# A change to a kernel

A Trainium2 kernel in raw Bass. Each change is traced through the code before it is run; then its result is given, and at the end why.

## The inputs

From the reference program:

~~~python
kernel_name = 'mk_xattn_seq_d1_seqx_r2_9f31bb'
~~~

The reference program's inputs, by name, type and shape:

~~~text
x: float32 [16, 512, 512]
ctx_1024: float32 [16, 512, 512]
L0_xattn_wq: float32 [512, 512]
L0_xattn_wk: float32 [512, 512]
L0_xattn_wv: float32 [512, 512]
L0_xattn_bq: float32 [512]
L0_xattn_bk: float32 [512]
L0_xattn_bv: float32 [512]
L0_xattn_wo: float32 [512, 512]
L0_xattn_bo: float32 [512]
L0_xattn_ln1_g: float32 [512]
L0_xattn_ln1_b: float32 [512]
L0_xattn_ln2_g: float32 [512]
L0_xattn_ln2_b: float32 [512]
L0_xattn_w1: float32 [512, 2048]
L0_xattn_b1: float32 [2048]
L0_xattn_w2: float32 [2048, 512]
L0_xattn_b2: float32 [512]
~~~

## The kernel

This version passes the check below. Parts that the changes do not touch are left out, as marked.

~~~python
from contextlib import ExitStack
import concourse.bass as bass
from concourse import mybir
from concourse.alu_op_type import AluOpType as ALU
ACT = mybir.ActivationFunctionType
F32 = mybir.dt.float32
F32R = mybir.dt.float32r
BF16 = mybir.dt.bfloat16
P = 128
EPS = 1e-5
MASKED = 3.0e38
HEADS = 16
BANKS_S = 2
BANKS_D = 3
SLOTS_S = 4
LAG = 3
POS = [0, 1, 3, 2]
def tile_of(k):
    if k < 4:
        return 0, k, (0, 1)
    return 1, (k - 4) // 2, (2 + (k - 4) % 2,)
ACT_MOVES = [(5, 9, 11), (5, 9, 11), (3, 5, 7, 9, 11), (5, 9, 11)]
def act_moves(n):
    g, k = divmod(n, 12)
    return k in ACT_MOVES[g % 4]
ATTENTION_AT = {
    "wq_hi": 0, "wq_lo": 8192, "xnT_hi": 16384, "xnT_lo": 24576, "wk_hi": 32768, "wk_lo": 40960, "cT_hi": 49152,
    "cT_lo": 57344, "wv_hi": 65536, "wv_lo": 73728, "c_raw": 81920, "st_hi": 86016, "st_lo": 90112, "stack": 94208,
    "pT": 126976, "sm": 147456, "v_sb": 155648, "oT_hi": 163840, "oT_lo": 172032, "wo_hi": 180224, "wo_lo": 188416,
    "xt": 196608, "rT": 204800, "bo_row": 206848, "mask": 208896, "vec": 209920, "bqs": 210048, "mins": 210080,
    "sums": 210208, "recips": 210336, "stats": 210464, "mv": 210560, "ve": 210592, "rstd": 210624, "wq_scale": 210656,
    "ident": 210944, "nhalf": 211456}
FEED_AT = {
    "w1_hi": 0, "w1_lo": 28672, "g": 57344, "xn": 73728, "hT": 81920, "b_hi": 90112, "b_lo": 104448, "a_hi": 118784,
    "s_sums": 126976, "spare": 131072, "xr": 135168, "b2_row": 143360, "w2_hi": 145408, "w2_lo": 174080, "a_lo": 202752,
    "vecb": 211520, "statsb": 211648, "mvb": 211744, "veb": 211776, "rstdb": 211808}
def stage_a(nc, x, ctxT, wq, wk, wv, wo, vecs, bo, x1, feed_args):
    B, S, D = x.shape
    HD = D // HEADS
    KT = D // P
    QT = S // P
    NG = HEADS // 4
    TG = 12
# ... lines 44 to 67 stand in the diff
                done = 0
                for k, n in at.items():
                    steps[TG * g + k].append((job, done, done + n))
                    done += n
                assert done == COUNT[job[0]]
        return steps
    assert B > 2
    with ExitStack() as ctx:
        base = -(-nc.sbuf_base // 64) * 64
        def sb(name, shape, dt=F32):
            return nc.alloc_sbuf_tensor_at(name, shape, dt, offset=base + ATTENTION_AT[name])
        def pb(name):
            return ctx.enter_context(nc.psum_tensor(name, [P, 512], F32))
        def sem(name):
            return ctx.enter_context(nc.semaphore(name))
# ... lines 83 to 85 left out
        bqs = sb("bqs", [P, NG])
        wq_scale = sb("wq_scale", [P, KT])
        bo_row = sb("bo_row", [P, D])
        xt = sb("xt", [P, QT, D])
# ... lines 90 to 98 left out
        sm = sb("sm", [P, SLOTS_S, 512])
        pT = sb("pT", [P, 4, 1280])
        rT = sb("rT", [P, 512])
        oT_hi = sb("oT_hi", [P, NG, S], F32R)
        oT_lo = sb("oT_lo", [P, NG, S], F32R)
        mask = sb("mask", [P, 512], BF16)
        ident = sb("ident", [P, P])
        mins = sb("mins", [P, 2, 16])
        sums = sb("sums", [P, 2, 16])
        recips = sb("recips", [P, 2, 16])
# ... lines 109 to 114 left out
        raw = [pT_flat[:, 0:KT * D], pT_flat[:, KT * D:2 * KT * D], sm[:].rearrange("p t n -> p (t n)"),
               pT_flat[:, 0:KT * D]]
        assert SLOTS_S * 512 == KT * D
        bvx = rT[:].rearrange("p (t m) -> p t m", t=KT)
        bank_s = [pb(f"bank_s{i}") for i in range(BANKS_S)]
        bank_t = [pb(f"bank_t{i}") for i in range(2)]
        bank_v = pb("bank_v")
        bank_d = [pb(f"bank_d{i}") for i in range(BANKS_D)]
        vec_in, bo_in = sem("vec_in"), sem("bo_in")
        raw_in = [sem(f"raw_in{i}") for i in range(4)]
        x_in = [sem(f"x_in{t}") for t in range(4)]
        res_in, stored = sem("res_in"), sem("stored")
        c_in = [sem(f"c_in{i}") for i in range(2)]
        stacked = sem("stacked")
        carriers = sem("carriers")
        ready = sem("ready")
        consts, bias_mm, scaled, w_hi_done, w_lo_done, wo_lo_done, bvx_ok, bias_ok = (
            sem(n) for n in ("consts", "bias_mm", "scaled", "w_hi_done", "w_lo_done", "wo_lo_done", "bvx_ok", "bias_ok"))
# ... lines 133 to 140 stand in the diff
        bn_ok, mv_ok, ve_ok, rstd_ok, xn_ok, c_hi_ok, c_done, res_ok = (
            sem(n) for n in ("bn_ok", "mv_ok", "ve_ok", "rstd_ok", "xn_ok", "c_hi_ok", "c_done", "res_ok"))
        def jobs_of(steps):
            order, finished, ends = [], [], {}
            for n, slot in enumerate(steps):
                for job, first, last in slot:
                    if first == 0:
                        order.append((job, n // TG))
                    if last == COUNT[job[0]]:
                        finished.append((job, n // TG))
                    ends[job, n // TG] = n
            return order, finished, ends
        class Iteration:
            def __init__(self, b, start, steps, per_batch=0, first=False, last=False, tail=False):
                self.b, self.start, self.steps, self.per_batch = b, start, steps, per_batch
                self.first, self.last, self.tail = first, last, tail
                self.order, self.finished, self.ends = jobs_of(steps)
            def place(self, job, g):
                if g < 0:
                    return {"V0a": -1}[job]
                return self.order.index((job, g))
            def bank(self, job, g):
                return (self.start + self.place(job, g)) % BANKS_D
            def done(self, job, g):
                return self.b * self.per_batch + (self.start + self.finished.index((job, g)) + 1)
            def bank_wait(self, job, g):
                return self.b * (self.per_batch // BANKS_D) + ((self.start + self.place(job, g)) // BANKS_D + 1)
            def bank_read(self, job, g):
                return self.b * (self.per_batch // BANKS_D) + ((self.start + self.place(job, g)) // BANKS_D + 2)
# ... lines 170 to 173 left out
        pro = Iteration(0, 0, [[(job, 0, COUNT[job[0]])] for job in PRO], first=True)
# ... lines 175 to 178 left out
        def over_batches(eng, body):
            body(Iteration(0, len(PRO), first_plan, first=True))
            with eng.Fori(1, B - 1) as b:
# ... lines 182 to 187 left out
        last_it = Iteration(B - 1, mid_start + (B - 2) * PER, last_plan, last=True)
        tail_it = Iteration(B, last_it.start + count(last_plan), beside([TAIL], False, False), tail=True)
        banks = [bank_v, bank_d[tail_it.bank("O3", 0)], bank_d[tail_it.bank("O1", 0)], bank_d[tail_it.bank("O2", 0)],
                 bank_s[0], bank_s[1], bank_t[0], bank_t[1]]
        def bank_taken(t):
            return d_free[tail_it.bank(f"O{t}", 0)], tail_it.bank_read(f"O{t}", 0)
        feed_sync, feed_tensor, feed_vector, feed_scalar, feed_gpsimd = stage_b(
            nc, base, sem, banks, ident, nhalf, bank_taken, (stored, 64 * B + 16), x1, *feed_args)
        block = ctx.enter_context(nc.Block())
        @block.sync
        def _(sp):
# ... lines 199 to 202 left out
            def load_c(m, fb):
                sp.dma_start(c_raw[:, fb % 2, :], one(c_v, m)[:, fb, :]).then_inc(c_in[fb % 2], 16)
            def stack_parts(it, w, job, g, par, G):
                def copy(part, src):
                    sp.dma_start(stack[32 * part:32 * part + 32, par, w, :, :].bitcast(F32),
                                 src[:, w, :].bitcast(F32)).then_inc(stacked, 16)
                sp.wait_ge(qk_hi, G * 2 + (w + 1))
                for part in ((0, 1), (0, 2))[w]:
                    copy(part, st_hi)
                sp.wait_ge(d_free[it.bank(job, g)], it.bank_read(job, g))
                copy(2 - w, st_lo)
            sp.sem_inc(stored, 16)
            sp.dma_start(vec[:], vecs).then_inc(vec_in, 16)
            def load_x(m, t):
                sp.dma_start(xt[:, t, :], one(x_v, m)[:, t, :]).then_inc(x_in[t], 16)
# ... lines 218 to 227 left out
            sp.dma_start(bo_row[:], bo.partition_broadcast(P)).then_inc(bo_in, 16)
# ... lines 229 to 235 left out
            for w, job in enumerate(("Q0", "K0")):
                stack_parts(pro, w, job, 0, 0, 0)
            def stacks(it, g):
                if g > 0:
                    sp.wait_ge(scored, it.b * TB + TG * g)
                    sp.sem_inc(carriers, 1)
                elif not it.first:
                    sp.wait_ge(scored, it.b * TB)
                    sp.sem_inc(carriers, 1)
                for w, name in enumerate("QK"):
                    stack_parts(it, w, f"{name}{(g + 1) % NG}", g, (g + 1) % 2, it.b * NG + (g + 1))
            def store(it, t):
                g = 0 if it.tail or t == 0 else 1
                sp.wait_ge(d_free[it.bank(f"O{t}", g)], it.bank_read(f"O{t}", g))
                sp.dma_start(one(x1_v, it.b - 1)[:, t, :], xt[:, t, :]).then_inc(stored, 16)
            def body(it):
                b = it.b
                if it.tail:
                    sp.wait_ge(pv_done, B * (2 * NG) + 2)
# ... lines 255 to 258 left out
                if not it.last:
# ... lines 260 to 262 left out
                for g in range(2):
                    stacks(it, g)
                    if it.first and g == 0:
                        sp.wait_ge(dense, pro.done("X3", 0))
                    for t in ((0,), (1, 2, 3))[g]:
# ... lines 268 to 270 left out
                        if not it.last:
                            load_x(b + 1, t)
                stacks(it, 2)
                if not it.last:
# ... lines 275 to 278 left out
                    sp.wait_ge(dense, it.done("X3", 2))
                sp.dma_start(xt[:], one(x_v, b)).then_inc(res_in, 16)
                if not it.last:
                    stacks(it, 3)
                else:
                    sp.wait_ge(dense, it.done("V1b", 2))
                    feed_first()
            over_batches(sp, body)
            sp.wait_ge(stored, 64 * B + 16)
            feed_main()
        @block.tensor
        def _(pe):
            feed_begin, feed_transposes, feed_main = feed_tensor(pe)
            def split_product(out, lh, ll, rh, rl, first, last):
                pe.matmul(out, lh, rh, start=first, stop=False)
                pe.matmul(out, lh, rl, start=False, stop=False)
                return pe.matmul(out, ll, rh, start=False, stop=last)
            def dense_step(it, job, g, i, j):
                kind, bank = job[0], bank_d[it.bank(job, g)]
                if i == 0:
                    pe.wait_ge(d_free[it.bank(job, g)], it.bank_wait(job, g))
                if kind == "X":
                    t, m = int(job[1]), (0 if it is pro else it.b + 1)
                    pe.wait_ge(xn_ok, m * QT + (t + 1))
                    for f in range(KT):
                        mm = pe.transpose(bank[:, P * f:P * f + P], xt[:, t, P * f:P * f + P], ident[:])
                elif kind == "B":
                    pe.wait_ge(bvx_ok, 1)
                    pe.wait_ge(raw_in[3], 16)
# ... lines 308 to 318 stand in the diff
                        pe.wait_ge(wo_lo_done, 1)
                    if i == 0 and job == "O0":
                        pe.wait_ge(oT_done, it.b * NG + 1)
                    if i == 0 and job == "Q0":
                        for m in range(QT - BANKS_D, QT):
                            x, xg = f"X{m}", 0 if it is pro else 2
                            pe.wait_ge(d_free[it.bank(x, xg)], it.bank_read(x, xg))
                    for n in range(i, j):
                        tile, at = divmod(n, 12)
                        kt, part = divmod(at, 3)
                        if job == "K0" and part == 0:
                            pe.wait_ge(c_done, (0 if it is pro else it.b * 4 + 4) + (kt + 1))
                        if kind == "V":
                            kt, tile = n // 6, n // 3 % 2
                        cols, out = slice(P * t, P * t + P), bank[:]
                        if kind == "Q":
                            left, right, rows = w_of[0], xnT, slice(0, S)
                        elif kind == "K":
                            left, right, rows = w_of[1], cT, slice(0, S)
                        elif kind == "V":
                            left, right = cT, w_of[2]
                            cols = slice(P * (2 * t + tile), P * (2 * t + tile) + P)
                            rows = slice(HALF * "ab".index(job[2]), HALF * "ab".index(job[2]) + HALF)
                            out = bank[:, HALF * tile:HALF * tile + HALF]
                        else:
                            left, right, rows = oT, w_of[3], slice(0, D)
                            cols = slice(P * POS[t], P * POS[t] + P)
                        if kind == "V":
                            mm = pe.matmul(out, left[part // 2][:, kt, cols], right[part % 2][:, kt, rows],
                                           start=(n == 0), stop=(n >= 18), skip_group_check=True)
                            if job == "V1b" and n % 6 == 5 and n < 23:
                                mm.then_inc(c_used, 1)
                        else:
                            mm = pe.matmul(out, left[part // 2][:, kt, cols], right[part % 2][:, kt, rows],
                                           start=(at == 0), stop=(at == 11))
                if j == COUNT[kind]:
                    mm.then_inc(dense, 1)
            def score(it, n):
                g, k = divmod(n, TG)
                _, r, qts = tile_of(k)
                if k == 0:
                    pe.wait_ge(stacked, it.b * (96 * NG) + 96 * (g + 1))
                pe.wait_ge(masked, it.b * TB + (n + 1))
                off = 0
                for qt in qts:
                    w = P * (qt + 1)
                    mm = pe.matmul(bank_s[n % BANKS_S][:, off:off + w], stack[0:96, g % 2, 0, r, P * qt:P * qt + P],
                                   stack[0:96, g % 2, 1, r, 0:w], start=True, stop=True)
                    off += w
                mm.then_inc(scored, 1)
# ... lines 369 to 375 stand in the diff
                mm.then_inc(transposed, 1)
            def pv(it, g, pair):
                last_tile = TG * g + (3 if pair == 0 else 11)
# ... lines 379 to 385 stand in the diff
                    pe.wait_ge(d_free[it.bank(name, at)], it.bank_read(name, at))
                if pair == 0:
                    parts = [(0, 0, 256, 0), (1, 256, 128, 128)]
                else:
                    parts = [(0, 384, 256, 256), (1, 640, 256, 256), (2, 896, 256, 256), (3, 1152, 128, 256)]
                for j, at, w, to in parts:
                    for r in range(4):
                        h = 4 * (g % NG) + r
                        mm = pe.matmul(bank_v[32 * r:32 * r + 32, to:to + w], v_sb[:, j, HD * h:HD * h + HD],
                                       pT[:, r, at:at + w], start=(j == 0), stop=(j == len(parts) - 1),
                                       skip_group_check=True)
                mm.then_inc(pv_done, 1)
# ... lines 398 to 400 left out
            pe.sem_inc(transposed, SLOTS_S)
            pe.sem_inc(pv_done, 2)
            pe.wait_ge(vec_in, 16)
            pe.wait_ge(raw_in[0], 16)
            for g in range(NG):
                for kt in range(KT):
                    mm = pe.matmul(bank_s[0][:, g:g + 1], raw[0][:, D * kt + P * g:D * kt + P * g + P],
                                   vec[:, 1, kt:kt + 1], start=(kt == 0), stop=(kt == KT - 1))
            mm.then_inc(bias_mm, 1)
            pe.wait_ge(consts, 1)
            for job in PRO:
                if job == "Q0":
                    pe.wait_ge(w_lo_done, KT)
                if job == "K0":
                    pe.wait_ge(w_lo_done, KT + 1)
                if job == "V0a":
                    pe.wait_ge(w_lo_done, KT + 2)
                dense_step(pro, job, 0, 0, COUNT[job[0]])
            def body(it):
                for n, steps in enumerate(it.steps):
                    g, k = divmod(n, TG)
                    if it.tail and k == FEED_X_AT:
                        pe.wait_ge(masked, B * TB + BANKS_S)
                        for i in range(2):
                            pe.wait_ge(moved[i], B * (TB // 2) + 1)
                        feed_transposes()
                    if not it.tail:
                        score(it, n)
                    for job, i, j in steps:
                        dense_step(it, job, g, i, j)
                    if k == PV1_AT and not (it.first and g == 0):
                        pv(it, g - 1, 1)
                    if k == PV0_AT and not it.tail:
                        pv(it, g, 0)
# ... lines 435 to 441 stand in the diff
            pair, r, qts = tile_of(k)
            eng.wait_ge(transposed, it.b * TB + (n + 1 + SLOTS_S))
            eng.wait_ge(pv_done, it.b * (2 * NG) + (2 * g + pair + 1))
            bank = bank_t[n % 2]
            if pair == 0:
                out, src = pT[:, r, 0:384], bank[:, 0:384]
            else:
                qt = qts[0]
                first = 0 if qt == 3 else P
                out = pT[:, r, 384:1280].rearrange("p (c q) -> p c q", q=P)[:, first // P::2, :]
                src = bank[:, 0:P * (qt + 1)].rearrange("p (c q) -> p c q", q=P)
            copy(out, src).then_inc(moved[n % 2], 1)
        @block.vector
        def _(dve):
# ... lines 456 to 458 left out
            def layer_norm_stats(m, t):
                dve.wait_ge(x_in[t], m * 16 + 16)
                V.bn_stats(stats[:, t, :], xt[:, t, :]).then_inc(bn_ok, 1)
                if t < QT - 1:
                    return
                for t in range(QT):
                    dve.wait_ge(bn_ok, m * QT + (t + 1))
                    dve.sem_inc(carriers, 1)
                    V.bn_aggr(mv[:, t, :], stats[:, t, :]).then_inc(mv_ok, 1)
                dve.wait_ge(mv_ok, m * QT + QT)
                V.tensor_scalar(ve[:], mv[:, :, 1], EPS, None, ALU.add).then_inc(ve_ok, 1)
            def normalise(m, t):
                if t == 0:
                    dve.wait_ge(rstd_ok, m + 1)
                V.tensor_scalar(xt[:, t, :], xt[:, t, :], mv[:, t, 0:1], rstd[:, t:t + 1],
                                ALU.subtract, ALU.mult).then_inc(xn_ok, 1)
            def x_low(it, job, g, m):
                t = int(job[1])
                dve.wait_ge(x_hi, m * QT + (t + 1))
                cols = slice(P * t, P * t + P)
                V.tensor_tensor(xnT_lo[:, :, cols], bank_d[it.bank(job, g)][:].rearrange("p (f c) -> p f c", f=KT),
                                xnT_hi[:, :, cols].bitcast(F32), ALU.subtract).then_inc(d_free[it.bank(job, g)], 1)
            def qk_low(it, job, g, G):
# ... lines 482 to 484 left out
                V.scalar_tensor_tensor(st_lo[:, w, :], bank_d[bank][:], bias, st_hi[:, w, :].bitcast(F32),
                                       ALU.add, ALU.subtract).then_inc(d_free[bank], 1)
            def mask_and_max(it, n):
                g, k = divmod(n, TG)
                _, r, qts = tile_of(k)
                dve.wait_ge(scored, it.b * TB + (n + 1))
                dve.wait_ge(transposed, it.b * TB + (n + 1))
                dve.sem_inc(carriers, 1)
                off = 0
                for qt in qts:
                    w = P * (qt + 1)
                    c = 4 * POS[qt] + r
                    op = V.tensor_tensor_reduce(sm[:, n % SLOTS_S, off:off + w], bank_s[n % BANKS_S][:, off:off + w],
                                                mask[:, 512 - w:512], 1.0, 0.0, ALU.add, ALU.min,
# ... lines 499 to 510 stand in the diff
                dve.sem_inc(d_free[i], 1)
            dve.wait_ge(vec_in, 16)
            V.tensor_copy(bvx, vec[:, 4, :].unsqueeze(2).to_broadcast([P, KT, P])).then_inc(bvx_ok, 1)
            V.tensor_scalar(wq_scale[:], vec[:, 0, :], -SCALE, None, ALU.mult).then_inc(scaled, 1)
            def wq_low(kt):
                dve.wait_ge(w_hi_done, kt + 1)
                V.scalar_tensor_tensor(w_lo[0][:, kt, :], raw[0][:, D * kt:D * kt + D], wq_scale[:, kt:kt + 1],
                                       w_hi[0][:, kt, :].bitcast(F32), ALU.mult, ALU.subtract).then_inc(w_lo_done, 1)
            for t in range(QT):
                layer_norm_stats(0, t)
# ... lines 521 to 526 left out
            def weight_low(i, done):
                dve.wait_ge(w_hi_done, KT + i)
                V.tensor_tensor(w_lo[i][:].rearrange("p t n -> p (t n)"), raw[i],
                                w_hi[i][:].rearrange("p t n -> p (t n)").bitcast(F32),
                                ALU.subtract).then_inc(done, 1)
            for t in range(QT):
                x_low(pro, f"X{t}", 0, 0)
            dve.wait_ge(bias_mm, 1)
            V.tensor_tensor(bqs[:], bank_s[0][:, 0:NG], vec[:, 2, :], ALU.add).then_inc(bias_ok, 1)
            dve.wait_ge(bias_ok, 1)
            V.tensor_scalar(bqs[:], bqs[:], -SCALE, None, ALU.mult).then_inc(scaled, 1)
            weight_low(1, w_lo_done)
            dve.wait_ge(scaled, 2)
            qk_low(pro, "Q0", 0, 0)
            weight_low(2, w_lo_done)
            qk_low(pro, "K0", 0, 0)
            dve.wait_ge(dense, pro.done("B", 0))
            dve.wait_ge(bo_in, 16)
            V.tensor_tensor(bo_row[:], bank_d[pro.bank("B", 0)][:], bo_row[:],
                            ALU.add).then_inc(d_free[pro.bank("B", 0)], 1)
            weight_low(3, wo_lo_done)
            dve.wait_ge(consts, 2)
            def body(it):
                for n in range(len(it.steps) + it.tail):
                    g, k = divmod(n, TG)
                    if (n > LAG and not it.tail or n <= LAG and not it.first) and not act_moves(n - LAG - 1):
# ... lines 553 to 567 stand in the diff
                        for t in range(QT):
                            feed_normalise(0, t)
                        feed_w1(0, 0, 0)
                    if it.tail and n == 6:
                        feed_w1(0, 0, 1)
                    if it.tail and n == 7:
                        feed_w1(0, 0, 2)
                        feed_w1(0, 0, 3)
                    if it.tail and n == 8:
                        feed_h_low(0, "B11")
                        feed_h_sum(0, "T1")
                        feed_h_sum(0, "T3")
                    if it.tail and n == 9:
# ... lines 581 to 584 left out
                    if it.tail and n == 10:
# ... lines 586 to 588 left out
                    if it.tail and n == 11:
                        feed_w1(1, 1, 1)
                        feed_w1(1, 1, 2)
                    if not it.last and not it.tail:
# ... lines 593 to 598 left out
                    for job, jg in it.ended(n - 1):
                        if job[0] in "QK":
                            qk_low(it, job, jg, it.b * NG + (jg + 1))
                    for job, jg in it.ended(n):
                        if job[0] == "O":
                            t, bank = int(job[1]), it.bank(job, jg)
                            dve.wait_ge(dense, it.done(job, jg))
                            dve.wait_ge(res_ok, it.b * QT + (t + 1 - QT))
                            V.tensor_tensor(xt[:, t, :], bank_d[bank][:], xt[:, t, :],
                                            ALU.add).then_inc(d_free[bank], 1)
# ... lines 609 to 612 left out
        def _(act):
            A = nc.scalar
            feed_begin, feed_x_high, feed_w1_high, feed_h_high, feed_main = feed_scalar(act)
            feed_begin()
            def x_high(it, job, g):
                t = int(job[1])
                act.wait_ge(dense, it.done(job, g))
                A.copy(xnT_hi[:, :, P * t:P * t + P],
                       bank_d[it.bank(job, g)][:].rearrange("p (f c) -> p f c", f=KT)).then_inc(x_hi, 1)
            def qk_high(it, job, g, G):
                w, hg, bank = "QK".index(job[0]), int(job[1]), it.bank(job, g)
                act.wait_ge(dense, it.done(job, g))
                if it is not pro:
                    act.wait_ge(stacked, G * 96)
                bias = bqs[:, hg:hg + 1] if w == 0 else vec[:, 3, hg:hg + 1]
                A.activation(st_hi[:, w, :], bank_d[bank][:], ACT.Identity, bias=bias,
                             scale=1.0).then_inc(qk_hi, 1)
            def v_copy(it, job, g):
                t, half, bank = int(job[1]), "ab".index(job[2]), it.bank(job, g)
                act.wait_ge(dense, it.done(job, g))
                ahead = 1 if g == NG - 1 else 0
                if not (it.first and not ahead):
                    act.wait_ge(pv_done, it.b * (2 * NG) + (2 * NG * (ahead - 1) + 4 * half + 6))
                A.copy(v_sb[:, 2 * t:2 * t + 2, HALF * half:HALF * half + HALF],
                       bank_d[bank][:].rearrange("p (t c) -> p t c", t=2)).then_inc(d_free[bank], 1)
            def exponential(it, n):
                g, k = divmod(n, TG)
                _, r, qts = tile_of(k)
                act.wait_ge(masked, it.b * TB + (n + 1 + BANKS_S))
                off = 0
                for qt in qts:
                    w = P * (qt + 1)
                    c = 4 * POS[qt] + r
                    row = sm[:, n % SLOTS_S, off:off + w]
                    op = A.activation(row, row, ACT.Exp, bias=mins[:, g % 2, c:c + 1], scale=-1.0,
# ... lines 648 to 659 stand in the diff
            def weight_high(i):
                act.wait_ge(raw_in[i], 16)
                A.copy(w_hi[i][:].rearrange("p t n -> p (t n)"), raw[i]).then_inc(w_hi_done, 1)
            act.wait_ge(scaled, 1)
            act.wait_ge(raw_in[0], 16)
            for kt in range(KT):
                A.activation(w_hi[0][:, kt, :], raw[0][:, D * kt:D * kt + D], ACT.Identity, bias=0.0,
                             scale=wq_scale[:, kt:kt + 1]).then_inc(w_hi_done, 1)
            weight_high(1)
            for t in range(QT):
                x_high(pro, f"X{t}", 0)
            weight_high(2)
            act.wait_ge(scaled, 2)
            qk_high(pro, "Q0", 0, 0)
            qk_high(pro, "K0", 0, 0)
            weight_high(3)
            v_copy(pro, "V0a", 0)
            def body(it):
                for n in range(len(it.steps)):
                    g, k = divmod(n, TG)
                    x_ended = any(job[0] == "X" for job, _ in it.ended(n))
                    if (n > LAG and not it.tail or n <= LAG and not it.first) and act_moves(n - LAG - 1):
                        move_tile(act, A.copy, it, n - LAG - 1)
                    for job, jg in it.ended(n):
                        if job[0] == "V" and x_ended:
                            v_copy(it, job, jg)
                    for job, jg in it.ended(n):
                        if job[0] == "X":
                            x_high(it, job, jg)
# ... lines 689 to 696 stand in the diff
                        if job[0] in "QK":
                            qk_high(it, job, jg, it.b * NG + (jg + 1))
                        if job[0] == "V" and not x_ended:
                            v_copy(it, job, jg)
                    if it.tail and n == 1:
                        feed_w1_high(0, 0, ["A11"])
                    if it.tail and n == 3:
                        feed_w1_high(0, 0, ["A22"])
                    if it.tail and n == 4:
                        feed_w1_high(0, 0, ["A12"])
                    if it.tail and n == 5:
                        feed_w1_high(0, 0, ["S1", "S3"])
                    if it.tail and n == 7:
# ... lines 710 to 715 left out
                    if it.tail and n == 8:
                        for name in ("B11", "B21", "B22"):
                            feed_h_high(name)
                    if it.tail and n == 9:
                        for name in ("T1", "T3", "T2"):
                            feed_h_high(name)
                    if it.tail and n == 10:
                        feed_h_high("T4")
                        feed_w1_high(1, 1, ["A11", "A22", "A12"])
                    if it.tail and n == 11:
                        feed_w1_high(1, 1, ["S1", "S3", "S2", "S4"])
            over_batches(act, body)
            act.wait_ge(dense, tail_it.done("O3", 0))
            feed_main()
        @block.gpsimd
        def _(pool):
            G_ = nc.gpsimd
            feed_inverse_root, feed_main = feed_gpsimd(pool)
            def context(m, fb):
                pool.wait_ge(c_in[fb % 2], m * 32 + 16 * (fb // 2 + 1))
                pool.sem_inc(carriers, 1)
                G_.tensor_copy(cT_hi[:, fb, :], c_raw[:, fb % 2, :]).then_inc(c_hi_ok, 1)
                pool.wait_ge(c_hi_ok, m * 4 + (fb + 1))
                G_.tensor_tensor(out=cT_lo[:, fb, :], in0=c_raw[:, fb % 2, :], in1=cT_hi[:, fb, :].bitcast(F32),
                                 op=ALU.subtract).then_inc(c_done, 1)
# ... lines 741 to 761 stand in the diff
            G_.memset(nhalf[:], -0.5).then_inc(ready, 1)
            pool.wait_ge(ready, 3)
            G_.affine_select(out=ident[:], in_=ident[:], compare_op=ALU.is_equal, fill=0.0, base=0,
                             pattern=[[-1, P]], channel_multiplier=1).then_inc(consts, 1)
            G_.affine_select(out=mask[:, 384:512], in_=mask[:, 384:512], compare_op=ALU.is_ge, fill=MASKED, base=0,
                             pattern=[[-1, P]], channel_multiplier=1).then_inc(consts, 1)
            inverse_root(0)
# ... lines 769 to 802 stand in the diff
    B, S, D = x1.shape
    F = w1.shape[1]
    KT = D // P
    QT = S // P
    C = S // 2
    assert D == S and F == 4 * D and KT == 4
    STEPS = [(0, 0), (0, 1), (0, 2), (0, 3), (0, 4), (0, 5), (1, 0), (0, 6),
             (1, 1), (1, 2), (1, 3), (1, 4), (1, 5), (1, 6)]
    X_AFTER = {8: 0, 9: 1, 10: 2, 11: 3}
    COPIES = [(0, "P1"), (0, "P5"), (0, "U2"), (1, "P1"), (1, "P5"), (1, "U2")]
    ADDS = [(0, "C11"), (0, "C12"), (0, "C22"), (1, "C11"), (1, "C12"), (1, "C22")]
# ... lines 814 to 836 left out
    sums = sb("s_sums", [P, 4, C])
# ... lines 838 to 852 left out
    carriers = sem("carriersb")
    vec_in, b2_in = sem("vecb_in"), sem("b2_in")
    raw_in = [sem(f"rawb_in{i}") for i in range(4)]
    xn_in, xr_in, b_in, b_stored, stored = (sem(n) for n in ("xn_in", "xr_in", "b_in", "b_stored", "out_stored"))
    w_hi_ok, w_sum_ok, w_lo_ok = (sem(n) for n in ("w_hi_ok", "w_sum_ok", "w_lo_ok"))
    bn_ok, mv_ok, ve_ok, rstd_ok, xn_ok = (sem(n) for n in ("bnb_ok", "mvb_ok", "veb_ok", "rstdb_ok", "xnb_ok"))
    x_t, hT_ok = sem("x_t"), sem("hT_ok")
    b_hi_ok, b_sum_ok, b_lo_ok = (sem(n) for n in ("b_hi_ok", "b_sum_ok", "b_lo_ok"))
    step1, copied, added, gelu = (sem(n) for n in ("step1", "copied", "added", "gelu"))
    a_hi_ok, a_sum_ok, a_lo_ok = (sem(n) for n in ("a_hi_ok", "a_sum_ok", "a_lo_ok"))
    step2, summed, xr_ok = (sem(n) for n in ("step2", "summed", "xr_ok"))
# ... lines 864 to 873 left out
    sums_rows = sums[:].rearrange("p a c -> p (a c)").rearrange("p (t n) -> p t n", t=2)
# ... lines 875 to 901 left out
    def sync(sp):
# ... lines 903 to 916 left out
        def begin():
            sp.sem_inc(stored, 32)
# ... lines 919 to 933 left out
        def body(c, ph, first, last, ahead=False):
# ... lines 935 to 955 left out
            if ph == 1 and not last or ph == 0 and last:
                sp.wait_ge(step1, at(c, STEPS, (1, 6)))
                sp.wait_ge(b_stored, 32 * B)
# ... lines 959 to 969 left out
        def main():
# ... lines 971 to 979 left out
            sp.wait_ge(stored, 64 * B + 32)
        return begin, first_loads, second_loads, main
    def tensor(pe):
        def x_transpose(m, f, bank):
            if f == 0:
                pe.wait_ge(xn_ok, m * QT + QT)
            for t in range(QT):
                mm = pe.transpose(bank[:, P * t:P * t + P], xn[:, t, P * f:P * f + P], ident[:])
            mm.then_inc(x_t, 1)
# ... lines 989 to 994 left out
        def layer1(c, ph, first, d, at_place):
# ... lines 996 to 999 left out
            if d == 0 and ph == 1 and at_place == 0:
                pe.wait_ge(b_in, (c - B) * 32 + 32)
# ... lines 1002 to 1021 left out
            for m in range(2):
                cols = slice(P * (2 * d + m), P * (2 * d + m) + P)
                for kt in range(2):
                    mm = block_product(bank[:, C * m:C * m + C], w1_hi[:, at_place, kt, cols],
                                       w1_lo[:, at_place, kt, cols], b_hi[:, at_place, kt, :],
                                       b_lo[:, at_place, kt, :], at_place < 3 and m == 0 and kt == 0)
            mm.then_inc(step1, 1)
        def layer2(c, ph, first, k):
# ... lines 1030 to 1047 left out
            for h in range(2):
# ... lines 1049 to 1051 left out
                for kt in (2 * h, 2 * h + 1):
                    for t in range(2):
                        rows = slice(P * t, P * t + P)
                        mm = block_product(bank[:, C * t:C * t + C], a_hi[:, k % 2, kt, rows],
                                           a_lo[:, k % 2, kt, rows], w2_hi[:, k, kt, :], w2_lo[:, k, kt, :],
                                           k in (0, 1, 3) and kt == 0 and t == 0)
                mm.then_inc(step2, 1)
        def begin():
            pe.sem_inc(step1, len(STEPS))
            pe.sem_inc(step2, len(HALVES))
# ... lines 1062 to 1085 left out
    def vector(dve):
        V = nc.vector
        def layer_norm_stats(m, t):
# ... lines 1089 to 1093 left out
            for t in range(QT):
                dve.wait_ge(bn_ok, m * QT + (t + 1))
                dve.sem_inc(carriers, 1)
                V.bn_aggr(mv[:, t, :], stats[:, t, :]).then_inc(mv_ok, 1)
            dve.wait_ge(mv_ok, m * QT + QT)
            V.tensor_scalar(ve[:], mv[:, :, 1], EPS, None, ALU.add).then_inc(ve_ok, 1)
        def normalise(m, t):
            if t == 0:
                dve.wait_ge(rstd_ok, m + 1)
            V.tensor_scalar(xn[:, t, :], xn[:, t, :], mv[:, t, 0:1], rstd[:, t:t + 1],
                            ALU.subtract, ALU.mult).then_inc(xn_ok, 1)
        def low(out_, value, high, sem_):
            V.tensor_tensor(out_, value, high.bitcast(F32), ALU.subtract).then_inc(sem_, 1)
        def w1_parts(u, part, stage):
# ... lines 1108 to 1113 left out
            if stage == 0:
                operand_low("A11")
                operand_low("A22")
                V.tensor_tensor(q["A22"], q["A21"], q["A22"], ALU.add).then_inc(w_sum_ok, 1)
# ... lines 1118 to 1168 left out
        def add(c, d, name):
            place, bank, copy = {"C11": (2, bank_z, "P1"), "C12": (4, bank_y, "U2"), "C22": (5, bank_x[d], "P5")}[name]
            dve.wait_ge(copied, at(c, COPIES, (d, copy)))
            dve.wait_ge(step1, at(c, STEPS, (d, place)))
            V.tensor_tensor(g_block(d, name), bank[:].rearrange("p (m s) -> p m s", m=2), g_block(d, name),
                            ALU.add).then_inc(added, 1)
        def a_sum(c, name, h):
            s = sums[:, 2 * h:2 * h + 2, :]
            if name == "S1":
                dve.wait_ge(gelu, at(c, GELUS, (h, "C22")))
                V.tensor_tensor(s, g_block(h, "C12"), g_block(h, "C22"), ALU.add).then_inc(a_sum_ok, 1)
# ... lines 1180 to 1192 left out
        def add_b2(c, first, t):
# ... lines 1194 to 1197 left out
            V.tensor_tensor(xr[:, t, :], xr[:, t, :], b2_row[:], ALU.add).then_inc(xr_ok, 1)
        def sum_out(c, ph, k):
# ... lines 1200 to 1202 left out
            if k == 0:
                if ph == 1:
                    dve.wait_ge(xr_ok, (c - B) * QT + QT)
# ... lines 1206 to 1211 left out
            V.tensor_tensor(o, bank[:].rearrange("p (t n) -> p t n", t=2), o, ALU.add).then_inc(summed, 1)
        def begin():
            for s, n in ((b_sum_ok, 4), (b_lo_ok, 7), (added, len(ADDS)), (a_sum_ok, len(A_SUMS)), (a_lo_ok, len(A_LOW)),
                         (summed, len(OUTPUTS))):
                dve.sem_inc(s, n)
# ... lines 1217 to 1324 left out
    def scalar(act):
        A = nc.scalar
        def x_high(m, f, bank):
            act.wait_ge(x_t, m * KT + (f + 1))
            A.activation(hT[:, f, :], bank[:], ACT.Identity, bias=vec[:, KT + f:KT + f + 1],
                         scale=vec[:, f:f + 1]).then_inc(hT_ok, 1)
        def w1_high(u, part, names):
            q = w1_quarters(raw1[u])
            cols = slice(C * part, C * part + C)
            for name in names:
                if name == "A11":
                    act.wait_ge(raw_in[u % 4], 32 * (u // 4) + 32)
                    if u >= 4:
                        act.wait_ge(step1, at(B - 1, STEPS, (part, 6)))
                if name in S_SUMS:
                    act.wait_ge(w_sum_ok, 4 * u + (S_SUMS.index(name) + 1))
                A.copy(w1_hi[:, PLACE1_A.index(name), :, cols], q[S_AT[name]]).then_inc(w_hi_ok, 1)
        def t_high(n, q, hi, hi_ok, sum_ok, name):
            if name in T_SUMS:
                act.wait_ge(sum_ok, n * 4 + (T_SUMS.index(name) + 1))
            A.copy(hi(name), q[T_AT[name]]).then_inc(hi_ok, 1)
        def w2_high(u, part, names):
            kts = slice(2 * part, 2 * part + 2)
            for name in names:
                if name == "B11":
                    act.wait_ge(raw_in[u % 4], 32 * (u // 4) + 32)
                    if u >= 4:
                        act.wait_ge(step2, at(B - 1, HALVES, (6, part)))
# ... lines 1353 to 1358 left out
        def copy(c, d, name):
            place, bank, to = {"P1": (0, bank_x[d], "C11"), "P5": (1, bank_y, "C22"), "U2": (3, bank_x[d], "C12")}[name]
            act.wait_ge(step1, at(c, STEPS, (d, place)))
            A.copy(g_block(d, to), bank[:].rearrange("p (m s) -> p m s", m=2)).then_inc(copied, 1)
# ... lines 1363 to 1374 left out
        def a_high(c, k, h):
# ... lines 1376 to 1383 left out
            A.copy(a_part(a_hi, k, h), a_source(k, h)).then_inc(a_hi_ok, 1)
        def begin():
            for s, n in ((b_hi_ok, 7), (copied, len(COPIES)), (gelu, len(GELUS)), (a_hi_ok, len(A_HIGH))):
                act.sem_inc(s, n)
# ... lines 1388 to 1476 left out
    def gpsimd(pool):
        G_ = nc.gpsimd
        def inverse_root(m):
            pool.wait_ge(ve_ok, m + 1)
            G_.tensor_tensor(out=rstd[:], in0=ve[:], in1=nhalf[:], op=ALU.pow).then_inc(rstd_ok, 1)
# ... lines 1482 to 1487 left out
def build(nc, x, ctxT, wq, wk, wv, wo, vecs_a, bo, w1, w2, vecs_b, b2, out):
    x1 = nc.dram_tensor("x1_scratch", tuple(x.shape), F32).ap()
    b_scratch = nc.dram_tensor("b_scratch", (x.shape[0], 2, P, 14 * 256), F32).ap()
    stage_a(nc, x, ctxT, wq, wk, wv, wo, vecs_a, bo, x1, (b_scratch, w1, w2, vecs_b, b2, out))
def kernel(x, ctx_1024, **w):
# ... lines 1493 to 1496 left out
    D = x.shape[-1]
# ... lines 1498 to 1524 left out
~~~

## The check

Each version is built for the chip and then run in the instruction-level simulator with its race detector on. The run must end, and the outputs must be finite and agree with the reference within bounds. A version can fail by a data race, a semaphore race, a deadlock, NaN or inf, wrong values, a read of memory that it has not written, or a refusal by the build. The simulator fills memory that was never written with NaN and refuses most reads of bytes that still belong to an earlier tile.

## Change 1, to the kernel above

~~~diff
--- before.py
+++ after.py
@@ -44,24 +44,24 @@
     TB = NG * TG
     SCALE = float(HD) ** -0.5
     HALF = D // 2
-    COUNT = {"X": 4, "Q": 12, "K": 12, "V": 24, "R": 4, "O": 12, "B": 4}
+    COUNT = {"X": 4, "Q": 12, "K": 12, "V": 24, "O": 12, "B": 4, "N": 1}
     PRO = ["X0", "X1", "X2", "X3", "Q0", "K0", "B", "V0a"]
     BESIDE = [
-        [("Q1", {0: 6, 1: 6}), ("K1", {2: 6, 3: 6}), ("V1a", {4: 6, 6: 6, 7: 6, 8: 6}), ("R", {5: 4}), ("O0", {10: 6, 11: 6})],
-        [("Q2", {0: 6, 1: 6}), ("K2", {2: 6, 3: 6}), ("R", {4: 4}), ("O1", {4: 6, 6: 6}), ("O2", {7: 6, 8: 6}), ("O3", {9: 5, 10: 7})],
-        [("Q3", {0: 6, 1: 6}), ("K3", {2: 6, 3: 6}), ("R", {4: 4}), ("V0b", {4: 8, 5: 8, 6: 8}), ("X0", {7: 4}), ("V1b", {7: 9, 8: 9, 9: 6}),
+        [("Q1", {0: 6, 1: 6}), ("K1", {2: 6, 3: 6}), ("V1a", {4: 6, 6: 6, 7: 6, 8: 6}), ("O0", {10: 6, 11: 6})],
+        [("Q2", {0: 6, 1: 6}), ("K2", {2: 6, 3: 6}), ("N", {3: 1}), ("O1", {4: 6, 6: 6}), ("O2", {7: 6, 8: 6}), ("O3", {9: 5, 10: 7})],
+        [("Q3", {0: 6, 1: 6}), ("K3", {2: 6, 3: 6}), ("V0b", {4: 8, 5: 8, 6: 8}), ("X0", {7: 4}), ("V1b", {7: 9, 8: 9, 9: 6}),
          ("X1", {8: 4}), ("X2", {9: 4}), ("X3", {10: 4})],
-        [("Q0", {0: 6, 1: 6}), ("K0", {2: 6, 3: 6}), ("R", {4: 4}), ("V0a", {4: 4, 6: 4, 7: 4, 8: 4, 10: 4, 11: 4})],
+        [("Q0", {0: 6, 1: 6}), ("K0", {2: 6, 3: 6}), ("V0a", {4: 4, 6: 4, 7: 4, 8: 4, 10: 4, 11: 4})],
     ]
-    TAIL = [("R", {5: 4}), ("O0", {8: 12}), ("O1", {9: 12}), ("O2", {10: 12}), ("O3", {11: 12})]
-    R_AT, PV1_AT, PV0_AT, O_PROD_AT, O_HIGH_AT, O_HIGH_LATE = 4, 5, 9, 6, 7, 11
+    TAIL = [("O0", {8: 12}), ("O1", {9: 12}), ("O2", {10: 12}), ("O3", {11: 12})]
+    PV1_AT, PV0_AT, O_OUT_AT, O_HIGH_AT, O_HIGH_LATE = 5, 9, 6, 7, 11
     FEED_X_AT = 6
     STATS_AT, NORMALISE_AT = ((1, 8), (1, 11), (2, 1), (2, 4)), ((2, 5), (2, 6), (2, 6), (2, 7))
     def beside(groups, first, last):
         steps = [[] for _ in range(TG * len(groups))]
         for g, jobs in enumerate(groups):
             for job, at in jobs:
-                if job == "R" and first and g == 0 or job[0] == "O" and first:
+                if job[0] == "O" and first:
                     continue
                 if last and (job[0] == "X" or job in ("Q0", "K0", "V0a")):
                     continue
@@ -133,8 +133,8 @@
         scored, masked, probs, transposed, pv_done = (
             sem(n) for n in ("scored", "masked", "probs", "transposed", "pv_done"))
         moved = [sem(f"moved{i}") for i in range(2)]
-        recip_ok, rexp_ok, o_prod, oT_hi_ok, oT_done = (
-            sem(n) for n in ("recip_ok", "rexp_ok", "o_prod", "oT_hi_ok", "oT_done"))
+        recip_ok, p_scaled, o_out, oT_hi_ok, oT_done = (
+            sem(n) for n in ("recip_ok", "p_scaled", "o_out", "oT_hi_ok", "oT_done"))
         dense = sem("dense")
         d_free = [sem(f"d_free{i}") for i in range(BANKS_D)]
         qk_hi, x_hi, c_used = sem("qk_hi"), sem("x_hi"), sem("c_used")
@@ -308,11 +308,9 @@
                     for kt in range(KT):
                         mm = pe.matmul(bank[:], bvx[:, kt, :], raw[3][:, D * kt:D * kt + D],
                                        start=(kt == 0), stop=(kt == KT - 1))
-                elif kind == "R":
-                    pe.wait_ge(rexp_ok, it.b * NG + g)
-                    for c in range(QT):
-                        mm = pe.transpose(bank[:, P * c:P * c + P],
-                                          rT[:, P * c:P * c + P], ident[:])
+                elif kind == "N":
+                    pe.sem_inc(dense, 1)
+                    return
                 else:
                     t = int(job[1])
                     if i == 0 and job == "O0" and not it.tail:
@@ -369,7 +367,7 @@
             def p_transpose(it, n):
                 k = n % TG
                 _, r, qts = tile_of(k)
-                pe.wait_ge(probs, it.b * TB + (n + 1))
+                pe.wait_ge(p_scaled, it.b * TB + (n + 1))
                 pe.wait_ge(moved[n % 2], it.b * (TB // 2) + (n // 2 + 1))
                 for c in range(sum(qt + 1 for qt in qts)):
                     mm = pe.transpose(bank_t[n % 2][:, P * c:P * c + P], sm[:, n % SLOTS_S, P * c:P * c + P], ident[:])
@@ -379,7 +377,7 @@
                 for i in range(2):
                     pe.wait_ge(moved[i], it.b * (TB // 2) + ((last_tile + 1) // 2 + 1))
                 if pair == 0:
-                    pe.wait_ge(o_prod, it.b * NG + (g + 1))
+                    pe.wait_ge(o_out, it.b * NG + (g + 1))
                 if g in (0, 2):
                     name = f"V{pair}{'ab'[g // 2]}"
                     at = {"V0a": -1, "V1a": 0, "V0b": 2, "V1b": 2}[name]
@@ -435,7 +433,7 @@
                     if n >= LAG and not it.tail or n < LAG and not it.first:
                         p_transpose(it, n - LAG)
             over_batches(pe, body)
-            pe.wait_ge(o_prod, B * NG + 1)
+            pe.wait_ge(o_out, B * NG + 1)
             feed_main()
         def move_tile(eng, copy, it, n):
             g, k = divmod(n, TG)
@@ -499,12 +497,19 @@
                                                 mins[:, g % 2, c:c + 1])
                     off += w
                 op.then_inc(masked, 1)
-            def o_product(it, g):
-                dve.wait_ge(d_free[it.bank("R", g + 1)], it.bank_read("R", g + 1))
+            def reciprocal(it, n):
+                g, k = divmod(n, TG)
+                _, r, qts = tile_of(k)
+                c = 4 * POS[qts[0]] + r
+                at = slice(c, c + 5, 4) if len(qts) == 2 else slice(c, c + 1)
+                dve.wait_ge(probs, it.b * TB + (n + 1))
+                V.reciprocal(recips[:, g % 2, at], sums[:, g % 2, at]).then_inc(recip_ok, 1)
+            def o_out_of_bank(it, g):
+                dve.wait_ge(oT_done, it.b * NG + (g + 1))
                 dve.wait_ge(pv_done, it.b * (2 * NG) + (2 * g + 4))
-                V.tensor_tensor(rT[:], bank_v[:], rT[:], ALU.mult).then_inc(o_prod, 1)
+                V.tensor_copy(rT[:], bank_v[:]).then_inc(o_out, 1)
             dve.sem_inc(masked, BANKS_S)
-            dve.sem_inc(o_prod, 1)
+            dve.sem_inc(o_out, 1)
             for i in range(2):
                 dve.sem_inc(moved[i], 1)
             for i in range(BANKS_D):
@@ -553,15 +558,17 @@
                         move_tile(dve, V.tensor_copy, it, n - LAG - 1)
                     if not it.tail:
                         mask_and_max(it, n)
+                    if not (it.first and n == 0) and not (it.tail and n > 0):
+                        reciprocal(it, n - 1)
                     for job, jg in it.ended(n):
+                        if job[0] == "N":
+                            dve.wait_ge(dense, it.done(job, jg))
+                            dve.sem_inc(d_free[it.bank(job, jg)], 1)
                         if job[0] == "X":
                             x_low(it, job, jg, it.b + 1)
                     beside_previous = g < NG and not (it.first and g == 0) and n < len(it.steps)
-                    if k == 1 and beside_previous:
-                        dve.wait_ge(probs, it.b * TB + TG * g)
-                        V.reciprocal(recips[:, (g - 1) % 2, :], sums[:, (g - 1) % 2, :]).then_inc(recip_ok, 1)
-                    if k == O_PROD_AT and beside_previous:
-                        o_product(it, g - 1)
+                    if k == O_OUT_AT and beside_previous:
+                        o_out_of_bank(it, g - 1)
                     if it.last and g == NG - 1 and 7 <= k < 7 + QT:
                         feed_stats(0, k - 7)
                     if it.tail and n == 2:
@@ -648,12 +655,8 @@
                                       accum_out=sums[:, g % 2, c:c + 1])
                     off += w
                 op.then_inc(probs, 1)
-            def r_copy(it, g):
-                bank = it.bank("R", g + 1)
-                act.wait_ge(dense, it.done("R", g + 1))
-                A.copy(rT[:], bank_d[bank][:]).then_inc(d_free[bank], 1)
             def o_high(it, g):
-                act.wait_ge(o_prod, it.b * NG + (g + 2))
+                act.wait_ge(o_out, it.b * NG + (g + 2))
                 if g == 0 and not it.first:
                     act.wait_ge(dense, it.done("O3", 1))
                 A.copy(oT_hi[:, g % NG, :], rT[:]).then_inc(oT_hi_ok, 1)
@@ -689,8 +692,6 @@
                     if not it.tail:
                         exponential(it, n)
                     if not (it.first and g == 0):
-                        if k == R_AT:
-                            r_copy(it, g - 1)
                         if k == (O_HIGH_LATE if g == 1 else O_HIGH_AT):
                             o_high(it, g - 1)
                     for job, jg in it.ended(n):
@@ -741,21 +742,26 @@
             def inverse_root(m):
                 pool.wait_ge(ve_ok, m + 1)
                 G_.tensor_tensor(out=rstd[:], in0=ve[:], in1=nhalf[:], op=ALU.pow).then_inc(rstd_ok, 1)
-            def expand(it, g):
-                pool.wait_ge(recip_ok, it.b * NG + (g + 1))
-                pool.wait_ge(oT_done, it.b * NG + (g + 1))
+            def scale(it, n):
+                g, k = divmod(n, TG)
+                _, r, qts = tile_of(k)
+                pool.wait_ge(recip_ok, it.b * TB + (n + 1))
                 pool.sem_inc(carriers, 1)
-                G_.tensor_copy(rT[:].rearrange("p (c r d) -> p c r d", c=4, r=4), recips[:, g % 2, :].rearrange("p (c r) -> p c r", c=4).unsqueeze(3)
-                               .to_broadcast([P, 4, 4, HD])).then_inc(rexp_ok, 1)
+                off = 0
+                for qt in qts:
+                    w = P * (qt + 1)
+                    c = 4 * POS[qt] + r
+                    row = sm[:, n % SLOTS_S, off:off + w]
+                    op = G_.tensor_scalar(out=row, in0=row, scalar1=recips[:, g % 2, c:c + 1], scalar2=None, op0=ALU.mult)
+                    off += w
+                op.then_inc(p_scaled, 1)
             def o_low(it, g):
                 pool.wait_ge(oT_hi_ok, it.b * NG + (g + 1))
                 G_.tensor_tensor(out=oT_lo[:, g % NG, :], in0=rT[:], in1=oT_hi[:, g % NG, :].bitcast(F32),
                                  op=ALU.subtract).then_inc(oT_done, 1)
-            def residual(b):
+            def residual(b, t):
                 pool.wait_ge(res_in, b * 16 + 16)
-                for t in range(QT):
-                    G_.tensor_tensor(out=xt[:, t, :], in0=xt[:, t, :], in1=bo_row[:],
-                                     op=ALU.add).then_inc(res_ok, 1)
+                G_.tensor_tensor(out=xt[:, t, :], in0=xt[:, t, :], in1=bo_row[:], op=ALU.add).then_inc(res_ok, 1)
             pool.sem_inc(oT_done, 1)
             G_.memset(ident[:], 1.0).then_inc(ready, 1)
             G_.memset(mask[:], 0.0).then_inc(ready, 1)
@@ -769,34 +775,33 @@
             pool.wait_ge(xn_ok, QT)
             for fb in range(KT):
                 context(0, fb)
+            pool.wait_ge(d_free[pro.bank("B", 0)], pro.bank_read("B", 0))
+            RESIDUAL_AT = {2: 0, 3: 1, 5: 2, 6: 3}
+            O_LOW_AT = {7: -1, 23: 0, 31: 1, 43: 2}
+            CONTEXT_AT = {32: 0, 33: 1, 35: 2, 36: 3}
             def body(it):
-                if not it.first:
-                    expand(it, -1)
+                if it.tail:
                     o_low(it, -1)
-                if it.tail:
-                    residual(B - 1)
+                    for t in range(QT):
+                        residual(B - 1, t)
                     return
-                expand(it, 0)
-                o_low(it, 0)
-                expand(it, 1)
-                if not it.last:
-                    inverse_root(it.b + 1)
-                o_low(it, 1)
-                if not it.last:
-                    for fb in range(KT):
+                for n in range(TB):
+                    scale(it, n)
+                    if n in RESIDUAL_AT and not it.first:
+                        residual(it.b - 1, RESIDUAL_AT[n])
+                    if n in O_LOW_AT and not (it.first and n == 7):
+                        o_low(it, O_LOW_AT[n])
+                    if n == 26 and not it.last:
+                        inverse_root(it.b + 1)
+                    if n in CONTEXT_AT and not it.last:
+                        fb = CONTEXT_AT[n]
                         if fb < KT - 1:
                             pool.wait_ge(c_used, it.b * (KT - 1) + (fb + 1))
                         else:
                             pool.wait_ge(dense, it.done("V1b", 2))
                         context(it.b + 1, fb)
-                expand(it, 2)
-                o_low(it, 2)
-                if it.first:
-                    pool.wait_ge(d_free[pro.bank("B", 0)], pro.bank_read("B", 0))
                 if it.last:
                     feed_inverse_root(0)
-                else:
-                    residual(it.b)
             over_batches(pool, body)
             feed_main()
 def stage_b(nc, base, sem, banks, ident, nhalf, bank_taken, x1_stored, x1, b_scratch, w1, w2, vecs, b2, out):
~~~

### Trace

1. Hunks in order.
 - Job tables: `R` leaves `COUNT`, `BESIDE` and `TAIL`. `N` (count 1) enters group 1 at step 3. This moves every `dense` count and `bank_d` rotation.
 - Semaphores: `rexp_ok` and `o_prod` go, `p_scaled` and `o_out` come.
 - `dense_step`: `R` transposed rT; `N` runs `pe.sem_inc(dense, 1)` and returns.
 - `p_transpose` waits `p_scaled`; `pv` and the end of tensor wait `o_out`.
 - Vector: `reciprocal` per tile, `o_out_of_bank` copies bank_v to rT, and an `N` branch increments `d_free`.
 - Scalar: `r_copy` goes; `o_high` waits `o_out`.
 - Pool: `scale` multiplies sm in place; `residual` takes t; the body is a loop over 48 tiles.

2. Bank rotation. A middle batch holds 4 jobs (Q1, K1, V1a, O0), 6 (Q2, K2, N, O1, O2, O3), 8 and 3, which is 21. 21 is 7 × 3, so `per_batch // BANKS_D` is exact. The first batch drops the four O jobs: 17 after the 8 of `PRO`. Jobs `V0a` stay last before group 0, so `place` = -1 still names them. In the tail O3, O1, O2 have places 3, 1, 2, giving three different banks for stage B. The rotation closes.

3. Tile chain. Could `scale` race on sm? The Scalar engine writes the row and increments `probs`. `reciprocal` waits `probs >= it.b*TB + n+1`, Pool waits `recip_ok` at the same count, and PE waits `p_scaled`. The slot's next writer, `mask_and_max(n+4)`, waits `transposed` at n+5, which with the initial 4 means tile n was transposed. Closed. Columns: for qts (0, 1), c is r and 4+r, and `slice(c, c+5, 4)` picks both. A single qt picks one. recips is reused 24 tiles later, behind that same `transposed` chain. Pool touches only SBUF, and each lane's data stays on its own partitions.

4. Deadlock through Pool? At n = 26 Pool waits `ve_ok`, made by the Vector engine at step 28 (STATS_AT (2,4)). That step needs transposed tile 24, whose scale Pool has already done. At n = 7 `o_low(-1)` needs `o_high` of k = 6, which needs `o_out` of k = 6, which needs `pv_done` from PE step 5. PE step 5 transposes tile 2. At 32, 33 and 35 the `c_used` counts come from V1b at PE steps 31, 32, 32; at 36 `dense` of V1b comes at step 33. PE step 33 transposes tile 30, already scaled. The `reciprocal` of tile 47 runs at n = 0 of the next body: `divmod(-1, 12)` is (-1, 11), and -1 % 2 = 1 matches group 3. In the tail only n = 0 runs. No cycle.

5. rT. `o_out_of_bank(it, g-1)` waits `oT_done >= it.b*NG + g`, so the previous Pool read of rT has ended. The initial Pool increment serves the first. PE's later overwrite of bank_v waits `o_out`. O0 waits `oT_done >= it.b*NG + 1`, reached after `o_low(-1)`. Closed. rT doubles as `bvx`, but the Vector engine waited `dense` for B in the prologue.

6. Residual. Pool runs it at n = 2, 3, 5, 6 of the next batch after `res_in`; O0 is added at step 11 after `res_ok`. bo_row is covered by the moved wait on `d_free` of B's bank, which the Vector engine increments in its prologue. Closed.

7. Now `N` on PE. Step 15 of each batch holds K2 (6, 12), appended first, then N (0, 1). The code executed is K2's last matmul with `mm.then_inc(dense, 1)`, then for N `pe.wait_ge(d_free[...], bank_wait)`, then `pe.sem_inc(dense, 1)` with no engine instruction.
 In the first batch the order is pro 8, then Q1 = 9, K1 = 10, V1a = 11, Q2 = 12, K2 = 13, N = 14. So `done("K2", 1)` = 13 and `done("N", 1)` = 14.
 Could N's increment land before K2's? The PSUM page of the Trainium skill says semaphore operations are executed on the sequencer, which waits only for earlier instructions to be dispatched, so an increment after a matmul can fire while that matmul is in flight.
 Does the wait in front order it? N has place 5, number 8 + 5 = 13, bank 1. The previous user of bank 1 is number 10, V1a, released by `v_copy`. K2 is number 12, on bank 0. The wait says nothing of K2's matmul and is often already met.

8. Who waits for 13? `qk_high` runs `act.wait_ge(dense, it.done(job, g))` for K2. From `dense` = 12, after Q2, either K2's matmul or N's `sem_inc` can give 13. If N's gives it, the Scalar engine reads bank 0 while PE is still accumulating into it. That is a wait which different increments can meet, and the bank conflict follows from it. It recurs in middle batches, where N's bank belonged to O0, not K2.

9. Other standalone increments. `pe.sem_inc(transposed, SLOTS_S)` and `pe.sem_inc(pv_done, 2)` stand before any matmul incrementing those semaphores. `carriers` has no wait in the printed lines. So N's is of a new kind: after a matmul in flight, on the same semaphore.

10. The Vector side of N. `dve.wait_ge(dense, it.done(job, jg))` then `dve.sem_inc(d_free[...], 1)`. The previous increment of that `d_free` was met by PE before N's own increment. If both PE increments have landed, N's count 14 is sound. The next user of this bank is three jobs on. This half is ordered.

11. Weighing. Rotation, tile chain, Pool order, rT and residual all close. The one open place is `pe.sem_inc(dense, 1)` directly behind K2's last matmul, where nothing holds the sequencer until the matmul completes. The race detector should meet it in the first batch at step 15, as two unordered increments of `dense` under the wait of K2's `qk_high`. A data race on K2's bank is the second reading of the same fault. The forecast is a semaphore race; a pass remains possible if the builder makes the increment wait for the engine.

Verdict before the run: it fails with a semaphore race (chance of passing: 24 in 100).

### Result

The version failed with a semaphore race.

~~~text
SemaphoreRace: PE (I-943) increments semaphore 137:dense from 13 to 14 and is not ordered after Activation (I-8529)'s wait for it >= 12, which can be met by PE (I-911) (incremented it to 12) and also by this update: on hardware the wait may pass after either.
~~~

## Trying a fix

Step 7 found this fault: I-943 is N's `pe.sem_inc(dense, 1)`, 13 to 14. The message names an earlier wait than step 8: at least 12, `qk_high` for Q2, met by I-911. N's increment must follow K2's completed matmul, which covers the waits for 12 and 13.

~~~diff
--- before.py
+++ after.py
@@ -310,4 +310,5 @@
                                        start=(kt == 0), stop=(kt == KT - 1))
                 elif kind == "N":
+                    pe.wait_ge(dense, it.done("K2", g))
                     pe.sem_inc(dense, 1)
                     return
~~~

K2 finishes just before N in every batch, so the wait asks for 13 in the first one. N's increment is then ordered after every increment counted by the Scalar engine's waits for 12 and 13, and later matmuls follow it on PE. K2's matmul needs nothing that comes after N, so no deadlock arises, and no count or bank moves. The remaining risk is a second fault in the large rewrite of Pool and Vector work that the first one hid. Chance of passing: 84 in 100.

The patched version passed the check.

The pass confirms that waiting for `it.done("K2", g)` before N's `sem_inc` closes the reported race; the patched version was not run on a chip. It cures the fault, because N's increment now follows the increments that the waits for Q2's and K2's counts count. It also orders more than that: PE issues nothing after N's place until K2's last matmul has completed. The change itself stays whole, but the run tested no hunk of it alone.

## Why change 1 failed

The deciding rule, from the Trainium skill's PSUM page, is that a sequencer increment waits for earlier instructions to be dispatched, not completed. N's own wait on `d_free` shows only that V1a's bank was released. Before the change the place was held by `R`, whose increment rode on its last `pe.transpose`, and matmuls complete in order.

A chip is exposed too: by the same rule K2's wait for 13 can pass early, and reading a bank under matmul writes gives wrong data or a collision (not run).

The trace in hindsight. The forecast was right. Step 7 decided it, by setting `pe.sem_inc(dense, 1)` behind an in-flight matmul under the dispatch rule.

Step 11 is false in "under the wait of K2's `qk_high`": the message names the wait for `>= 12`, and 12 is Q2's count; K2's is 13. Step 8 examined only the wait for 13, which is exposed by the same rule but is not the reported pair.

The bank numbers recount correctly: V1a 10 and N 13 on bank 1, K2 12 on bank 0.

Step 4 is false in "`o_high` of k = 6": `O_HIGH_AT` is 7, and only `O_OUT_AT` is 6. The conclusion of no cycle stands, since tile 7's exponential there needs only tile 3 transposed.

Step 1 is false in "every `dense` count": the old tables skipped `R` in group 0 of the first batch, and N takes the 14 that `R` of group 1 had, so the prologue's counts and the first batch's counts up to K3's 16 did not move.

Step 4 took the place of the statistics call from `STATS_AT`; the calling lines are left out. The patched version keeps the job counts, `scale`, `reciprocal`, rT and residual paths, and N's `d_free` handover of step 10, so its pass settles those doubts for the simulator.

To carry over. When a placeholder job replaces real PE work, check how its count on a shared completion semaphore is ordered. For each `>=` wait that does not count it, the increment is safe if it is ordered after that wait or after the increments which that wait counted; an engine instruction that carries it or a wait in front of it can give that order. Test a bare `sem_inc` against every wait on that semaphore that may still be outstanding, not only the nearest.
